# A change to a kernel

A Trainium2 kernel in raw Bass. Each change is traced through the code before it is run; then its result is given, and at the end why.

## The inputs

From the reference program:

~~~python
kernel_name = 'mk_adaln_d1_jaxref_r4_376f7b'
~~~

The reference program's inputs, by name, type and shape:

~~~text
L0_attn_x: float32 [1, 2048, 512]
L0_attn_Q_w: float32 [16, 512, 128]
L0_attn_Q_b: float32 [16, 128]
L0_attn_K_w: float32 [16, 512, 128]
L0_attn_K_b: float32 [16, 128]
L0_attn_V_w: float32 [16, 512, 128]
L0_attn_V_b: float32 [16, 128]
L0_attn_O_w: float32 [16, 128, 512]
L0_attn_O_b: float32 [512]
L0_ffn_Wr: float32 [512, 64]
L0_ffn_router_bias: float32 [64]
L0_ffn_Wg: float32 [64, 512, 128]
L0_ffn_Wu: float32 [64, 512, 128]
L0_ffn_Wd: float32 [64, 128, 512]
L0_ffn_Sg: float32 [2, 512, 512]
L0_ffn_Su: float32 [2, 512, 512]
L0_ffn_Sd: float32 [2, 512, 512]
L0_c: float32 [1, 512]
L0_wmod: float32 [512, 3072]
~~~

## The kernel

This version passes the check below. Parts that the changes do not touch are left out, as marked.

~~~python
from contextlib import ExitStack
import numpy as np
import concourse.bass as bass
from concourse import mybir
F32 = mybir.dt.float32
F32R = mybir.dt.float32r
BF16 = mybir.dt.bfloat16
F16 = mybir.dt.float16
I32 = mybir.dt.int32
U32 = mybir.dt.uint32
ALU = mybir.AluOpType
ACT = mybir.ActivationFunctionType
AX_X = mybir.AxisListType.X
P = 128
class SbufMap:
    def __init__(self, nc, at):
        self.nc, self.at = nc, at
    def place(self, name, shape, dtype):
        size = int(np.prod(shape[1:])) * (2 if dtype in (BF16, F16) else 4)
        t = self.nc.alloc_sbuf_tensor_at(name, list(shape), dtype, offset=self.at)
        self.at += (size + 31) // 32 * 32
        return t
def adaln_block(nc, x, Q_w, Q_b, K_w, K_b, V_w, V_b, O_w, O_b, Wr, router_bias, Wg, Wu, Wd, Sg, Su, Sd,
                c_in, wmod, out):
    _, S, D = x.shape
# ... lines 26 to 31 left out
    DC = D // P
    QB = S // 512
    TB = 4
# ... lines 35 to 44 left out
    with ExitStack() as ctx:
        def sem(name):
            return ctx.enter_context(nc.semaphore(name))
        def bank(name):
            return ctx.enter_context(nc.psum_tensor(name, [P, 512], F32))
        STRIPS, GENS, PTS = 4, 3, 4
        PSCALE = 2.0 ** 14
        strip = [bank(f"strip{i}") for i in range(STRIPS)]
        gen = [bank(f"gen{i}") for i in range(GENS)]
        pv = bank("pv")
        base = (nc.sbuf_base + 63) // 64 * 64
        keep = SbufMap(nc, base)
        ident = keep.place("ident", [P, P], F32)
        causal = keep.place("causal", [P, TB * P], BF16)
        modT = keep.place("modT", [P, 6 * DC], F32)
# ... lines 60 to 88 left out
        a = SbufMap(nc, keep.at)
# ... lines 90 to 119 left out
        raw = [a.place(f"w{n}_raw", [P, DC, P], F32) for n in "qkv"]
        kqv_at = a.at
        kT_hi = a.place("kT_hi", [P, S], F16)
        kT_lo = a.place("kT_lo", [P, S], F16)
        qT_hi = a.place("qT_hi", [P, 512], F16)
        qT_lo = a.place("qT_lo", [P, 512], F16)
        n1.append(a.place("n1_1", [P, TB, D], F32))
        assert a.at <= kqv_at + 2 * (S + 512) * 4
        a.at = v16_at = kqv_at + 2 * (S + 512) * 4
        v16 = a.place("v16", [P, QB, 2, TB, P], F16)
        vT16 = a.place("vT16", [P, 2, 512], F16)
        at_f = a.place("at_f", [P, 512], F32)
        a.at += DC * P * 2
        exps_at = a.at
        exps = a.place("exps", [P, TB, S], F32)
        halves_at = a.at
        p_hi16 = a.place("p_hi16", [P, QB, TB, 512], F16)
        p_lo16 = a.place("p_lo16", [P, QB, TB, 512], F16)
        pT_at = a.at
        pT = a.place("pT", [P, PTS, 2, TB, TB, P], F16)
        spare_at = a.at
        assert a.at <= nc.sbuf_usable_end, a.at
        pre = SbufMap(nc, halves_at)
        wmod_a = pre.place("wmod_a", [P, DC, 2 * D], F32)
        wmod_b = pre.place("wmod_b", [P, DC, 2 * D], F32)
        assert pre.at <= pT_at, pre.at
        x_sb = SbufMap(nc, pT_at).place("x_sb", [P, NT, D], F32)
        HH = TB
        AUS, AFS = 4, 2
        WOS = len(raw)
        assert H == QB * DC and D == 512
        wo = SbufMap(nc, hT_at).place("wo", [P, H, 2, D], F32R)
        assert hT_at + H * 2 * D * 4 <= w_at
        def wo_part(part, hd):
            return wo[:, (hd + H // 2) % H, part, :]
        def wo_raw(hd):
            return raw[hd % WOS][:].rearrange("p c d -> p (c d)")
        EARLY = 6
        a_early = SbufMap(nc, w_at).place("a_early", [P, EARLY, HH, P], F32)
        gob = SbufMap(nc, kqv_at - D * 4).place("gob", [P, D], F32)
        o = SbufMap(nc, kqv_at)
        a_hi, a_lo = [], []
        for i in range(AUS):
            a_hi.append(o.place(f"a_hi{i}", [P, HH, P], F32R))
            a_lo.append(o.place(f"a_lo{i}", [P, HH, P], F32R))
        a_f = o.place("a_f", [P, AFS, HH, P], F32)
        assert o.at <= v16_at, o.at
        acc = SbufMap(nc, pT_at).place("acc", [P, NT, D], F32)
        assert spare_at - pT_at >= NT * D * 4
        h2T_hi = SbufMap(nc, halves_at).place("h2T_hi", [P, DC, S], F32R)
        h2T_lo = SbufMap(nc, exps_at).place("h2T_lo", [P, DC, S], F32R)
        assert exps_at + DC * S * 4 <= halves_at
        assert halves_at + DC * S * 4 <= pT_at
        EX = 4
        GATHS = 4
        f = SbufMap(nc, w_at)
# ... lines 176 to 178 left out
        s_raw = [SbufMap(nc, kqv_at - 3 * D * 4).place("s_raw0", [P, 3, D], F32)]
        assert f.at <= kqv_at - 3 * D * 4
        s_hi, s_lo = [None] * 3, [None] * 3
        f = SbufMap(nc, kqv_at)
# ... lines 183 to 187 left out
        f = SbufMap(nc, v16_at)
# ... lines 189 to 192 left out
        f = SbufMap(nc, hT_at)
# ... lines 194 to 199 left out
        tok_hot = SbufMap(nc, logitsT_at).place("tok_hot", [P, TOPK, NT // 2, E], F16)
        yb_at = f.at
        yb = f.place("yb", [P, EX, D], F32)
        slot_hot = SbufMap(nc, yb_at).place("slot_hot", [P, TOPK, NT // 2, CAP], F16)
# ... lines 204 to 221 left out
        assert f.at <= w_at, (f.at, w_at)
        xb_at = f.at
        xb = f.place("xb", [P, EX, D], F32)
        s_raw.append(f.place("s_raw1", [P, 3, D], F32))
        assert f.at <= kqv_at - 3 * D * 4
        r = SbufMap(nc, routed_experts_at)
        scores = r.place("scores", [P, NT, E], F32)
        onehot = [r.place(f"onehot{k}", [P, NT, E], BF16) for k in range(TOPK)]
        picked = r.place("picked", [P, NT, E], BF16)
        pos = r.place("pos", [P, NT // 2, E], F32)
        prod = r.place("prod", [P, NT, E], F32)
        r_stat = [r.place(f"r_stat{n}", [P, NT], F32) for n in range(4)]
        vals = r.place("vals", [P, NT, 8], F32)
        idx = r.place("idx", [P, NT, 8], U32)
        idx_f = r.place("idx_f", [P, NT, TOPK], F32)
        pos_k = r.place("pos_k", [P, NT, TOPK], F32)
        valid = r.place("valid", [P, NT, TOPK], F32)
        r_tmp = [r.place(f"r_tmp{n}", [P, NT, TOPK], F32) for n in range(2)]
        iota_i = r.place("iota_i", [P, CAP], I32)
        iota_f = r.place("iota_f", [P, CAP], F32)
        assert r.at <= experts_end, (r.at, experts_end)
        gath = [SbufMap(nc, at).place(f"gath{i}", [P, TOPK, D], F32) for i, at in enumerate(
            (yb_at, xb_at, routed_experts_at, routed_experts_at + TOPK * D * 4))]
        assert EX >= TOPK and 3 * EX >= 2 * TOPK and len(gath) == GATHS
        c_landed = sem("c_landed")
        mod_landed = [sem(f"mod_landed_{n}") for n in ("sa", "ca", "ga_sb", "cb_gb")]
        x_landed = [sem(f"x_landed{b}") for b in range(QB)]
        rows_landed, ob_landed = sem("rows_landed"), sem("ob_landed")
        raw_landed = [sem(f"raw_landed_{n}") for n in "qkv"]
        consts = sem("consts")
        c_step = sem("c_step")
        c_act = sem("c_act")
        mod_mm, mod_out = sem("mod_mm"), sem("mod_out")
        dve_step = sem("dve_step")
        pool_step = sem("pool_step")
        pool_waited, sp_waited, dve_waited = sem("pool_waited"), sem("sp_waited"), sem("dve_waited")
        tile_stat = sem("tile_stat")
        ln_stats, ln_rstd, ln_norm = sem("ln_stats"), sem("ln_rstd"), sem("ln_norm")
        ln_turned, ln_mod, ln_split = sem("ln_turned"), sem("ln_mod"), sem("ln_split")
        exps_clear = sem("exps_clear")
        w_step, w_split, bias_ready = sem("w_step"), sem("w_split"), sem("bias_ready")
        h_bounded, w_featured, abs_ready = sem("h_bounded"), sem("w_featured"), sem("abs_ready")
        sum_step, w_summed, w_bounds, bound_out = sem("sum_step"), sem("w_summed"), sem("w_bounds"), sem("bound_out")
        fac_step, fac_ready = sem("fac_step"), sem("fac_ready")
        cols_ready, at_scaled = sem("cols_ready"), sem("at_scaled")
        gen_done, gen_hi, gen_out = sem("gen_done"), sem("gen_hi"), sem("gen_out")
        strip_done, strip_out = sem("strip_done"), sem("strip_out")
        row_logits, row_probs = sem("row_logits"), sem("row_probs")
        rsum_scaled, rinv_ready = sem("rsum_scaled"), sem("rinv_ready")
        p_hi, p_lo = sem("p_hi"), sem("p_lo")
        p_turned = [sem(f"p_turned{i}") for i in range(PTS)]
# ... lines 273 to 309 left out
        def nth(kind, j, h):
            return h * NG + (G[kind, j] + 1)
        def bank_of(kind, j):
            return gen[G[kind, j] % GENS]
# ... lines 314 to 330 left out
        assert NG % GENS == 0 and NSTRIP % STRIPS == 0
# ... lines 332 to 342 left out
        def ln2_bank(b, ch):
            return strip[ch] if b < QB - 1 else gen[ch % 2]
# ... lines 345 to 349 left out
        EU = E // (len(MOE_CHUNKS) * QB)
# ... lines 351 to 358 left out
        GATE_UP, DOWNS = [(strip[3], gen[2])], [gen[1], pv]
        SUMS = [strip[2], pv, gen[0], gen[1]]
        GATE_UP_AFTER = GATE_UP + [(strip[0], strip[1])]
        e_turn, e_gateup, e_out = gen[0], strip[0:2], strip[2]
# ... lines 363 to 369 left out
        TABLES = {8: 0, 10: 1}
        block = ctx.enter_context(nc.Block())
        @block.sync
        def _(sp):
            def wait_alone(semaphore, value):
                sp.wait_ge(semaphore, value)
                sp.sem_inc(sp_waited, 1)
            sp.dma_start(c_col[:], c_in.rearrange("o (c p) -> p (o c)", p=P),
                         allow_slow_non_contiguous=True).then_inc(c_landed, 16)
            wm = wmod.rearrange("(c p) n -> p c n", p=P)
            xt = x.rearrange("o (t p) d -> p (o t) d", p=P)
            w_dram = [w.rearrange("h (c p) d -> h p c d", p=P) for w in (Q_w, K_w, V_w)]
            def load_x(b):
                sp.dma_start(x_sb[:, TB * b:TB * b + TB, :], xt[:, TB * b:TB * b + TB, :]).then_inc(x_landed[b], 16)
            for n, bias in enumerate((Q_b, K_b, V_b)):
                sp.dma_start(bias_rows[H * n:H * n + H, :], bias).then_inc(rows_landed, 16)
            for n in range(2):
                sp.dma_start(wmod_a[:, :, n * D:n * D + D], wm[:, :, n * D:n * D + D]).then_inc(mod_landed[n], 16)
            load_x(0)
            for n in range(3):
                sp.dma_start(raw[n][:], w_dram[n][0]).then_inc(raw_landed[n], 16)
            load_x(1)
            sp.dma_start(wmod_b[:], wm[:, :, 2 * D:4 * D]).then_inc(mod_landed[2], 16)
            load_x(2)
            load_x(3)
            sp.wait_ge(mod_mm, 3)
            sp.dma_start(wmod_a[:], wm[:, :, 4 * D:6 * D]).then_inc(mod_landed[3], 16)
            sp.wait_ge(abs_ready, 1)
            def load_weights(h):
                for n in range(3):
                    sp.wait_ge(w_featured, h * 3 + (n + 1))
                    sp.dma_start(raw[n][:], w_dram[n][bass.ds(h + 1, 1)].rearrange("o p c d -> (o p) c d")
                                 ).then_inc(raw_landed[n], 16)
            def turn_pair(h, j, r, g, part):
                rows = (p_hi16, p_lo16)[part][:, g, 2 * r:2 * r + 2, :].rearrange("p t c -> p (t c)")
                out = pT[:, slot_of(j, g), part, 2 * r:2 * r + 2].rearrange("p t k q -> p (t k) q")
                sp.dma_start_transpose(out, rows).then_inc(p_turned[slot_of(j, g)], 16)
            def turn_first_rows(h, j):
                wait_alone(p_hi, h * NT + (TB * j + 2))
                for g in range(j + 1):
                    wait_alone(pv_group, slot_free(groups_before(j) + g, h))
                    turn_pair(h, j, 0, g, 0)
                if j == 1:
                    turn_values(h, 1, h)
                wait_alone(p_lo, h * NT + (TB * j + 2))
                for g in range(min(j + 1, QB - 1)):
                    turn_pair(h, j, 0, g, 1)
            def turn_last_rows(h, j):
                wait_alone(p_hi, h * NT + (TB * j + 4))
                for g in range(j + 1):
                    if g == QB - 1:
                        turn_pair(h, j, 0, g, 1)
                    turn_pair(h, j, 1, g, 0)
                    if g == 0:
                        wait_alone(p_lo, h * NT + (TB * j + 4))
                    turn_pair(h, j, 1, g, 1)
            def turn_values(h, j, ready):
                wait_alone(gen_out, nth("v", j, ready) + GENS)
                if j == 0 and not (isinstance(h, int) and h == 0):
                    wait_alone(pv_group, h * GROUPS + (groups_before(QB - 1) + 1))
                sp.dma_start_transpose(v16[:, j].rearrange("p n t d -> p (n t) d"), vT16[:].rearrange("p n c -> p (n c)")
                                       ).then_inc(v_turned, 16)
            def store_at(h, j):
                wait_alone(at_ready, h * QB + (j + 2))
                sp.dma_start(at_dram[bass.ds(h, 1), :, 512 * j:512 * j + 512].rearrange("o p s -> (o p) s"), at_f[:]
                             ).then_inc(at_stored, 16)
            def stage(h, j, prev, nxt):
                if j == 0:
                    turn_values(h, 0, h)
                turn_first_rows(h, j)
                turn_last_rows(h, j)
                if prev is not None:
                    store_at(*prev)
                if nxt is not None and nxt[1] > 1:
                    turn_values(*nxt, nxt[0])
            load_weights(0)
            stage(0, 0, None, (0, 1))
            with sp.Fori(0, H - 2) as h:
                load_weights(h + 1)
                for hh, j, prev, nxt in stages(h, False):
                    stage(hh, j, prev, nxt)
            for hh, j, prev, nxt in stages(H - 2, False):
                stage(hh, j, prev, nxt)
            def load_wo(hd):
                if hd < WOS:
                    sp.wait_ge(w_split, 3 * H)
                else:
                    sp.wait_ge(wo_split, hd - WOS + 1)
                sp.dma_start(wo_raw(hd), O_w[hd]).then_inc(wo_landed[hd % WOS], 16)
            for hd in range(3):
                load_wo(hd)
            turn_first_rows(H - 1, 1)
            for hd in range(3, 5):
                load_wo(hd)
            turn_last_rows(H - 1, 1)
            store_at(H - 1, 0)
            turn_values(H - 1, 2, H - 1)
            for hd in range(5, 8):
                load_wo(hd)
            turn_first_rows(H - 1, 2)
            for hd in range(8, 10):
# ... lines 471 to 507 left out
            sp.wait_ge(gen_done, nth("v", j, h))
# ... lines 509 to 552 left out
            def load_expert(i, e):
                for dst, src in ((wg_sb, wg_dram), (wu_sb, wu_dram)):
                    sp.dma_start(dst[:, i, :, :], src[bass.ds(e, 1)].rearrange("o p c h -> (o p) c h")
# ... lines 556 to 567 left out
            for first, last in ((0, half), (half, E // EX - 1)):
                if first == half:
                    load_chunk(7)
                with sp.Fori(first, last) as g:
# ... lines 572 to 584 left out
        def _(pool):
            steps = [0]
            def link(ins):
                steps[0] += 1
                ins.then_inc(pool_step, 1)
                pool.wait_ge(pool_step, steps[0])
            def wait_alone(semaphore, value):
                pool.wait_ge(semaphore, value)
                pool.sem_inc(pool_waited, 1)
# ... lines 594 to 602 left out
            def ln_scales(base, b):
                pool.wait_ge(ln_stats, base + TB * b + TB)
                tiles = slice(TB * b, TB * b + TB)
                link(nc.gpsimd.tensor_scalar(veps[:, tiles], meanvar[:, tiles, 1], EPS, None, ALU.add))
# ... lines 607 to 633 left out
            def prepare(h):
# ... lines 635 to 644 left out
                nc.gpsimd.tensor_tensor(w_pair[:], w_abs[:, :, 0:2, :], w_abs[:, :, 2:4, :], ALU.add).then_inc(sum_step, 1)
                wait_alone(sum_step, h * 3 - 4)
                nc.gpsimd.tensor_tensor(w_one[:], w_pair[:, :, 0, :], w_pair[:, :, 1, :], ALU.add).then_inc(sum_step, 1)
                wait_alone(sum_step, h * 3 - 3)
                wait_alone(w_bounds, h)
                nc.gpsimd.tensor_tensor(w_sum[:], w_one[:], b_diag[:], ALU.add).then_inc(w_summed, 1)
            def split_weights(h):
                wait_alone(gen_done, nth("v", QB - 1, h - 1))
# ... lines 653 to 661 left out
            pool.wait_ge(mod_out, 1)
# ... lines 663 to 686 left out
            def gate(rows):
                sign, size = h_tmp[:, 0, :], h_tmp[:, 1, :]
                link(nc.gpsimd.tensor_scalar(sign, rows, 0.0, 2.0, ALU.is_ge, ALU.mult))
                link(nc.gpsimd.tensor_scalar(sign, sign, -1.0, None, ALU.add))
# ... lines 691 to 694 left out
            pool.wait_ge(mod_out, 4)
# ... lines 696 to 701 left out
            for hd in range(H):
                pool.wait_ge(gen_done, nth("v", 0 if hd < H // 2 else QB - 1, H - 1))
# ... lines 704 to 711 left out
            for i in range(NT):
                pool.wait_ge(xo_landed[i // TB], 16)
                nc.gpsimd.tensor_tensor(acc[:, i, :], acc[:, i, :], gob[:], ALU.add).then_inc(resid, 1)
# ... lines 715 to 757 left out
        def _(act):
            act.wait_ge(c_landed, 16)
            nc.scalar.activation(c_exp[:], c_col[:], ACT.Exp, scale=-1.0).then_inc(c_act, 1)
            def ln_modulate(b, ch):
                act.wait_ge(ln_turned, DC * b + ch + 1)
                if b >= 1:
                    act.wait_ge(ln_split, DC * (b - 1) + ch + 1)
                nc.scalar.activation(hT_hi[:, ch, 512 * b:512 * b + 512], strip[ch][:], ACT.Identity,
                                     bias=mod_shift[:, ch:ch + 1], scale=mod_scale[:, ch:ch + 1])
                nc.scalar.activation(h_tmp[:, ch, :], strip[ch][:], ACT.Identity,
                                     bias=mod_shift[:, ch:ch + 1], scale=mod_scale[:, ch:ch + 1]).then_inc(ln_mod, 1)
# ... lines 769 to 772 left out
            def take_gate(n):
                act.wait_ge(mod_mm, (4, 6)[n])
                nc.scalar.activation((ga_bc, gb_bc)[n][:], (pv, gen[2])[n][:], ACT.Copy).then_inc(mod_out, 1)
# ... lines 776 to 781 left out
            def gen_hi_of(kind, j, h):
                act.wait_ge(gen_done, nth(kind, j, h))
# ... lines 784 to 800 left out
            def probs_hi(h, j, prev, t):
                if t == 0 and prev is not None:
                    for g in range(min(j, prev[1]) + 1):
                        act.wait_ge(p_turned[slot_of(prev[1], g)], slot_turned(prev[1], g, prev[0]))
                act.wait_ge(rinv_ready, h * NT + (TB * j + t + 1))
                row = exps[:, t, 0:512 * (j + 1)].rearrange("p (g c) -> p g c", c=512)
                nc.scalar.activation(p_hi16[:, 0:j + 1, t, :], row, ACT.Copy, scale=rinv[:, t:t + 1]).then_inc(p_hi, 1)
            def attended(h, j):
# ... lines 809 to 811 left out
                nc.scalar.activation(at_f[:], pv[:], ACT.Identity, bias=at_bias[:, 0:1], scale=at_scale[:, 0:1]
# ... lines 813 to 819 left out
            def stage(h, j, prev, nxt, ahead=None):
                exp_row(h, j, 0)
                exp_row(h, j, 1)
                if j == 0:
# ... lines 824 to 827 left out
                    for t in range(TB):
                        probs_hi(h, j, prev, t)
                else:
                    probs_hi(h, j, prev, 0)
                    probs_hi(h, j, prev, 1)
                    exp_row(h, j, 2)
                    exp_row(h, j, 3)
                    probs_hi(h, j, prev, 2)
                    probs_hi(h, j, prev, 3)
# ... lines 837 to 848 left out
                act.wait_ge(raw_landed[n], 16)
                ins = nc.scalar.activation(w_abs[:, n], raw[n][:], ACT.Abs)
            ins.then_inc(abs_ready, 1)
            act.sem_inc(at_ready, 1)
            act.sem_inc(at_stored, 16)
            act.wait_ge(mod_out, 2)
            ln_modulate(0, 0)
            ln_modulate(0, 1)
            ln_modulate(0, 2)
            first_hi(0)
            ln_modulate(0, 3)
            first_hi(1)
            first_hi(2)
            take_gate(0)
            gen_hi_of("q", 0, 0)
            ln_modulate(1, 0)
            ln_modulate(1, 1)
            gen_hi_of("k", 0, 0)
            ln_modulate(1, 2)
            ln_modulate(1, 3)
            gen_hi_of("v", 0, 0)
            act.wait_ge(w_bounds, 1)
            weight_sizes(1)
# ... lines 872 to 885 stand in the diff
                for hh, j, prev, nxt in stages(h, False):
                    stage(hh, j, prev, nxt, h + 2)
            for hh, j, prev, nxt in stages(H - 2, False):
                stage(hh, j, prev, nxt)
            for hh, j, prev, nxt in stages(H - 1, True)[0:2]:
                stage(hh, j, prev, nxt)
            def take_a(u):
                if u < EARLY:
                    act.wait_ge(a_early_landed[u], 16)
                else:
                    act.wait_ge(a_landed[u % AFS], 16 * ((u - EARLY) // AFS + 1))
                if u >= AUS:
                    act.wait_ge(a_used, u - AUS + 1)
                nc.scalar.activation(a_hi[u % AUS][:], a_rows(u), ACT.Copy).then_inc(a_hi_ready, 1)
            h, j, prev = H - 1, QB - 1, (H - 1, QB - 2)
            exp_row(h, j, 0)
            exp_row(h, j, 1)
            probs_hi(h, j, prev, 0)
            probs_hi(h, j, prev, 1)
            exp_row(h, j, 2)
            exp_row(h, j, 3)
            take_a(0)
            take_a(1)
            probs_hi(h, j, prev, 2)
            take_a(2)
            probs_hi(h, j, prev, 3)
# ... lines 912 to 925 left out
            def ln2_mod(b, ch):
# ... lines 927 to 931 left out
                nc.scalar.activation(h2T_hi[:, ch, 512 * b:512 * b + 512], src[:], ACT.Identity,
                                     bias=modT[:, 3 * DC + ch:3 * DC + ch + 1], scale=scale_b[:, ch:ch + 1])
                nc.scalar.activation(h2_tmp[:], src[:], ACT.Identity,
                                     bias=modT[:, 3 * DC + ch:3 * DC + ch + 1], scale=scale_b[:, ch:ch + 1]
# ... lines 936 to 968 left out
            def shared_units(first, pairs, gate_up, chunks, beside):
                for step, (c, b) in enumerate(pairs):
                    n = first + step
# ... lines 972 to 981 left out
            def expert_T(e, i):
                act.wait_ge(xb_turned, e + (EX + 1))
                for ch in range(DC):
                    ins = nc.scalar.activation(xbT[:, i % 2, P * ch:P * ch + P], e_turn[:, P * ch:P * ch + P],
                                               ACT.Identity, bias=modT[:, 3 * DC + ch:3 * DC + ch + 1],
# ... lines 987 to 991 left out
            act.sem_inc(xbT_ready, 1)
            for m, c in enumerate(MOE_CHUNKS):
                split_chunk_hi(c + 1)
                with act.Fori(0, QB) as b:
                    first = b * EU + m * QB * EU
                    n = b + (UNIT_MOE + m * QB)
                    expert_T(first, 0)
                    shared_silu(n, 0, GATE_UP[0][0])
                    for i in range(EU):
                        if i + 1 < EU:
                            expert_T(first + (i + 1), i + 1)
                        expert_silu(first + i, i)
# ... lines 1004 to 1009 left out
        def _(dve):
            steps = [0]
            def link(ins):
                steps[0] += 1
                ins.then_inc(dve_step, 1)
                dve.wait_ge(dve_step, steps[0])
            dve.wait_ge(c_act, 1)
            link(nc.vector.tensor_scalar(c_sig[:], c_exp[:], 1.0, None, ALU.add))
            link(nc.vector.reciprocal(c_sig[:], c_sig[:]))
            link(nc.vector.tensor_tensor(sc_col[:], c_col[:], c_sig[:], ALU.mult))
            nc.vector.tensor_copy(sc_bc[:], sc_col[:].unsqueeze(2).to_broadcast([P, DC, P])).then_inc(c_step, 1)
            def ln_stat(base, b, rows):
                for t in range(TB * b, TB * b + TB):
                    ins = nc.vector.bn_stats(stats[:, t, :], rows[:, t, :])
                    if t < TB * b + TB - 1:
                        steps[0] += 1
                        ins.then_inc(dve_step, 1)
                    else:
                        link(ins)
                for t in range(TB * b, TB * b + TB):
                    nc.vector.bn_aggr(meanvar[:, t, :], stats[:, t, :]).then_inc(ln_stats, 1)
            def ln_normalise(base, b, rows, dst):
                dve.wait_ge(ln_rstd, base // TB + b + 1)
                dve.wait_ge(ln_stats, base + TB * b + TB)
                for t in range(TB):
                    i = TB * b + t
                    nc.vector.tensor_scalar(dst[:, t, :], rows[:, i, :], meanvar[:, i, 0:1], rstd[:, i:i + 1],
                                            ALU.subtract, ALU.mult).then_inc(ln_norm, 1)
            def columns(first, src):
                tmp = mod_tmp[:].rearrange("p (c d) -> p c d", c=DC)
# ... lines 1040 to 1048 stand in the diff
                if kind == "q":
                    ins = nc.vector.scalar_tensor_tensor(qT_lo[:], src[:], cols_now[:, BIAS_Q:BIAS_Q + 1], qT_hi[:], ALU.add,
                                                         ALU.subtract)
                elif kind == "k":
                    cols = slice(512 * j, 512 * j + 512)
                    ins = nc.vector.scalar_tensor_tensor(kT_lo[:, cols], src[:], cols_now[:, BIAS_K:BIAS_K + 1], kT_hi[:, cols],
                                                         ALU.add, ALU.subtract)
                else:
                    ins = nc.vector.tensor_tensor(vT16[:, 1, :], src[:], vT16[:, 0, :], ALU.subtract)
                ins.then_inc(gen_out, 1)
            def wait_alone(semaphore, value):
                dve.wait_ge(semaphore, value)
                dve.sem_inc(dve_waited, 1)
            def take_bounds(h, src):
                wait_alone(w_bounds, h + 1)
                nc.vector.tensor_reduce(most[:], src, AX_X, ALU.max).then_inc(bound_out, 1)
            def factors(h):
                wait_alone(bound_out, h + 1)
                nc.vector.tensor_scalar(bound[:], most[:], 1.0 / W_TOP, 1e-15, ALU.mult, ALU.add).then_inc(fac_step, 1)
                wait_alone(bias_ready, h + 1)
                nc.vector.tensor_copy(cols_next[:, BIAS_V:BIAS_V + 1], bias_now[:, 2:3])
                wait_alone(fac_step, h * FAC_STEPS + 1)
                wait_alone(w_split, h * 3)
# ... lines 1072 to 1083 left out
            def score_row(h, j, t):
                if j == 1:
                    dve.wait_ge(p_lo, h * NT + (t + 1))
                for ch in range(j + 1):
# ... lines 1088 to 1094 left out
                    else:
                        wait_alone(strip_done, h * NSTRIP + (u + 1))
                        nc.vector.tensor_tensor_reduce(exps[:, t, 512 * ch:512 * ch + w], strip[u % STRIPS][:, 0:w],
                                                       causal[:, TB * P - w:TB * P], 1.0, -3e38, ALU.add, ALU.max,
# ... lines 1099 to 1109 left out
            def probs_lo(h, j, t):
                dve.wait_ge(p_hi, h * NT + (TB * j + t + 1))
                row = exps[:, t, 0:512 * (j + 1)].rearrange("p (g c) -> p g c", c=512)
                nc.vector.scalar_tensor_tensor(p_lo16[:, 0:j + 1, t, :], row, rinv[:, t:t + 1], p_hi16[:, 0:j + 1, t, :],
                                               ALU.mult, ALU.subtract).then_inc(p_lo, 1)
            def stage(h, j, nxt, ahead=True):
# ... lines 1116 to 1125 left out
                if j == 0:
# ... lines 1127 to 1130 left out
                    probs_lo(h, j, 0)
                    probs_lo(h, j, 1)
                else:
                    probs_lo(h, j, 0)
                    row_inverse(h, j, 2)
                    probs_lo(h, j, 1)
# ... lines 1137 to 1139 left out
                probs_lo(h, j, 2)
                probs_lo(h, j, 3)
# ... lines 1142 to 1151 left out
            def ln_stat_of(b):
                dve.wait_ge(x_landed[b], 16)
                ln_stat(0, b, x_sb)
            bounds = strip[STRIPS - 1][:, 0:3 * P].rearrange("p (n d) -> p n d", n=3)
            def normalise_x(b):
                if b >= 2:
                    dve.wait_ge(ln_turned, DC * (b - 2) + DC)
                ln_normalise(0, b, x_sb, n1[b % 2])
            dve.wait_ge(mod_mm, 1)
            link(nc.vector.tensor_copy(biasT[:], pv[:, 0:3 * H]))
            nc.vector.scalar_tensor_tensor(sizesT[:], biasT[:], -1.0, biasT[:], ALU.mult, ALU.max).then_inc(mod_out, 1)
            dve.wait_ge(mod_mm, 2)
            columns(0, gen[0])
            ln_stat_of(0)
            dve.wait_ge(mod_mm, 3)
            columns(DC, gen[1])
            link(nc.vector.tensor_scalar(scale_a[:], modT[:, DC:2 * DC], 1.0, None, ALU.add))
            link(nc.vector.scalar_tensor_tensor(h_most[:], scale_a[:], -1.0, scale_a[:], ALU.mult, ALU.max))
            link(nc.vector.scalar_tensor_tensor(shift_most[:], modT[:, 0:DC], -1.0, modT[:, 0:DC], ALU.mult, ALU.max))
            link(nc.vector.scalar_tensor_tensor(h_bound[:], h_most[:], float(D) ** 0.5, shift_most[:], ALU.mult, ALU.add))
            link(nc.vector.tensor_scalar(h_bound[:], h_bound[:], 1e-30, None, ALU.max))
            nc.vector.tensor_copy(h_rows[:], h_bound[:].unsqueeze(2).to_broadcast([P, DC, P])).then_inc(h_bounded, 1)
            link(nc.vector.reciprocal(h_part[:], h_bound[:]))
            nc.vector.scalar_tensor_tensor(mod_scale[:], h_part[:], H_TOP, scale_a[:], ALU.mult, ALU.mult)
            link(nc.vector.scalar_tensor_tensor(mod_shift[:], h_part[:], H_TOP, modT[:, 0:DC], ALU.mult, ALU.mult))
            dve.sem_inc(mod_out, 1)
            dve.sem_inc(gen_out, GENS)
            dve.sem_inc(at_scaled, 2)
            normalise_x(0)
            take_bounds(0, gen[2][:, 0:3 * P].rearrange("p (n d) -> p n d", n=3))
            factors(0)
            take_columns(0)
            ln_stat_of(1)
            def first_lo(n):
                dve.wait_ge(w_step, n + 1)
                nc.vector.scalar_tensor_tensor(w_lo_t[n][:], w_f[n][:], fac[:, n:n + 1], w_hi_t[n][:], ALU.mult,
                                               ALU.subtract).then_inc(w_split, 1)
            first_lo(0)
            first_lo(1)
            normalise_x(1)
            first_lo(2)
            dve.wait_ge(mod_mm, 5)
            columns(3 * DC, gen[1])
            dve.sem_inc(c_step, 1)
# ... lines 1196 to 1201 stand in the diff
            dve.sem_inc(pv_group, GROUPS)
            score_row(0, 0, 0)
            score_row(0, 0, 1)
            row_inverse(0, 0, 0)
# ... lines 1206 to 1226 stand in the diff
            for hh, j, prev, nxt in stages(H - 2, False):
                stage(hh, j, nxt, ahead=False)
            for hh, j, prev, nxt in stages(H - 1, True)[0:2]:
                stage(hh, j, nxt)
            def ln2_lo(b, ch):
                dve.wait_ge(ln_mod, NT + DC * b + ch + 1)
                cols = slice(512 * b, 512 * b + 512)
                nc.vector.tensor_tensor(h2T_lo[:, ch, cols], h2_tmp[:], h2T_hi[:, ch, cols].bitcast(F32),
                                        ALU.subtract).then_inc(ln_split, 1)
            def ln_tile_stat(t):
                nc.vector.bn_stats(stats[:, t, :], acc[:, t, :]).then_inc(tile_stat, 1)
            def ln_means(b):
                dve.wait_ge(tile_stat, TB * b + TB)
                for t in range(TB * b, TB * b + TB):
                    nc.vector.bn_aggr(meanvar[:, t, :], stats[:, t, :]).then_inc(ln_stats, 1)
            def ln2_rows(b):
                if b >= 1:
                    dve.wait_ge(n2_stored, 16 * b)
                    dve.wait_ge(ln_turned, NT + DC * b)
                ln_normalise(NT, b, acc, n2[:, 0])
            def scale_chunk(c):
                buf, use = raw_of(c)
# ... lines 1249 to 1261 left out
            def out_tile(i):
# ... lines 1263 to 1267 left out
                nc.vector.tensor_tensor(o_tmp[:], gen[i % GENS][:], ga_bc[:], ALU.mult).then_inc(o_out, 1)
                dve.wait_ge(o_out, i + 1)
                dve.wait_ge(resid, i + 1)
                nc.vector.tensor_tensor(acc[:, i, :], o_tmp[:], acc[:, i, :], ALU.add).then_inc(o_summed, 1)
# ... lines 1272 to 1279 left out
            probs_lo(h, j, 0)
            row_inverse(h, j, 2)
            probs_lo(h, j, 1)
# ... lines 1283 to 1285 left out
            probs_lo(h, j, 2)
            split_a(2)
            probs_lo(h, j, 3)
# ... lines 1289 to 1325 left out
            def shared_out(o, tile, src):
                dve.wait_ge(down_done, o + 1)
                row = acc[:, bass.ds(tile, 1), :].rearrange("p o d -> p (o d)")
                nc.vector.tensor_tensor(row, src[:], row, ALU.add).then_inc(down_out, 1)
            def shared_units(first, outs, pairs, gate_up, chunks, beside):
                ends = max(c for c, b in pairs)
                for step, (c, b) in enumerate(pairs + [(None, None)]):
                    done = pairs[step - 1][1] if step >= 1 and pairs[step - 1][0] == ends else None
                    n = first + step
# ... lines 1335 to 1355 left out
            def route_scores(s):
# ... lines 1357 to 1359 left out
                link(nc.vector.tensor_tensor(scores[:, m], in_bank(s), rb_bc[:].unsqueeze(1).to_broadcast([P, half, E]),
                                             ALU.add))
                link(nc.vector.tensor_reduce(mx[:, m], scores[:, m], AX_X, ALU.max))
                nc.vector.tensor_tensor(prod[:, m], scores[:, m], wide(mx, s), ALU.subtract).then_inc(r_shift, 1)
            def route_best(s):
                m = tiles_of(s)
                dve.wait_ge(r_exp, s + 1)
                link(nc.vector.tensor_reduce(total[:, m], scores[:, m], AX_X, ALU.add))
# ... lines 1368 to 1373 left out
            def route_experts(s):
# ... lines 1375 to 1386 left out
                dve.sem_inc(experts_known, 1)
            def route_pick(s):
                m = tiles_of(s)
                link(nc.vector.tensor_tensor(picked[:, m], onehot[0][:, m], onehot[1][:, m], ALU.add))
                link(nc.vector.tensor_tensor(picked[:, m], picked[:, m], onehot[2][:, m], ALU.add))
                nc.vector.tensor_tensor(picked[:, m], picked[:, m], onehot[3][:, m], ALU.add).then_inc(picked_ready, 1)
                link(nc.vector.tensor_reduce(total[:, m], vals[:, m, 0:TOPK], AX_X, ALU.add))
# ... lines 1394 to 1396 left out
            def route_place(s, picks=(0, 1)):
# ... lines 1398 to 1401 left out
                for k in picks:
                    link(nc.vector.tensor_tensor(prod[:, m], onehot[k][:, m], pos[:], ALU.mult))
                    link(nc.vector.tensor_reduce(pos_k[:, m, k], prod[:, m], AX_X, ALU.add))
# ... lines 1405 to 1411 left out
            def route_rows(s):
# ... lines 1413 to 1416 left out
                link(nc.vector.scalar_tensor_tensor(t1[:, m], idx_f[:, m], float(CAP), t0[:, m], ALU.mult, ALU.add))
# ... lines 1418 to 1428 left out
            dve.sem_inc(xb_turned, EX)
            dve.sem_inc(yb_ready, EX)
            dve.sem_inc(gath_free, GATHS)
            for i in range(EX):
                dve.sem_inc(yb_stored[i], 16)
# ... lines 1434 to 1442 left out
            for m, c in enumerate(MOE_CHUNKS):
                scale_chunk(c + 1)
                split_chunk_lo(c + 1)
                with dve.Fori(0, QB) as b:
                    first = b * EU + m * QB * EU
# ... lines 1448 to 1450 left out
                    for i in range(EU):
                        expert_mult(first + i, i)
# ... lines 1453 to 1456 left out
                        if i >= 1:
                            expert_out(first + (i - 1), i - 1, use + (i - 1) // EX)
# ... lines 1459 to 1462 left out
                    expert_out(first + (EU - 1), EU - 1, use + (EU - 1) // EX)
            def combine_beside(step):
# ... lines 1465 to 1467 left out
                for t in COMBINE[step]:
                    for k in range(TOPK):
                        if k % 2 == 0:
                            dve.wait_ge(g_landed[t % GATHS][k // 2], (t // GATHS + 1) * 32)
                        link(nc.vector.scalar_tensor_tensor(acc[:, t, :], gath[t % GATHS][:, k, :], w_top[:, t, k:k + 1],
                                                            acc[:, t, :], ALU.mult, ALU.add))
                    dve.sem_inc(combined, 1)
                    dve.sem_inc(gath_free, 1)
# ... lines 1476 to 1480 left out
        def _(pe):
# ... lines 1482 to 1485 left out
            def mod_rows(o, rows):
                for ch in range(DC):
                    last = nc.tensor.matmul(o[:], sc_bc[:, ch, :], rows[:, ch, :], start=ch == 0, stop=ch == DC - 1)
                last.then_inc(mod_mm, 1)
            def ln_turn(b):
                for ch in range(DC):
                    if b >= 1:
                        pe.wait_ge(ln_mod, DC * (b - 1) + ch + 1)
                    if b == 2:
                        pe.wait_ge(strip_out, STRIPS + ch + 1)
                    for t in range(TB):
                        if ch == 0:
                            pe.wait_ge(ln_norm, TB * b + t + 1)
                        last = nc.tensor.transpose(strip[ch][:, P * t:P * t + P], n1[b % 2][:, t, P * ch:P * ch + P],
                                                   ident[:])
                    last.then_inc(ln_turned, 1)
            def project(kind, j, h):
                n = "qkv".index(kind)
                pe.wait_ge(gen_out, nth(kind, j, h))
                o = bank_of(kind, j)
                if kind == "q":
                    pe.wait_ge(ln_split, DC * (j + 1))
                if j == 0:
                    pe.wait_ge(w_split, h * 3 + (n + 1))
                for ch in range(DC):
                    cols = slice(512 * j, 512 * j + 512)
                    last = matmul3(o[:], w_hi_t[n][:, ch, :], w_lo_t[n][:, ch, :],
                                   hT_hi[:, ch, cols], hT_lo[:, ch, cols], ch == 0, ch == DC - 1)
                last.then_inc(gen_done, 1)
# ... lines 1515 to 1518 left out
            def score(h, j, bounds=True):
                pe.wait_ge(gen_out, nth("k", j, h) + GENS)
                for n, (t, ch, w) in enumerate(score_units(j)):
                    u = strips_before(j) + n
                    if j == 1 and n == STRIPS - 1 and bounds:
                        pe.wait_ge(bound_out, h + 2)
# ... lines 1525 to 1530 left out
            def sum_values(h, j):
                pe.wait_ge(at_ready, h * QB + (j + 1))
                pe.wait_ge(v_turned, h * (16 * QB) + 16 * (j + 1))
                for g in range(j + 1):
                    slot = slot_of(j, g)
                    pe.wait_ge(p_turned[slot], slot_turned(j, g, h))
                    for kt in range(TB):
                        t0 = kt if g == j else 0
                        out = pv[:, P * t0:512].rearrange("p (t q) -> p t q", q=P)
# ... lines 1540 to 1555 left out
            def stage(h, j, prev, nxt, bounds=True, ahead=True):
                score(h, j, bounds)
                if j == 0:
                    project("q", *reversed(nxt))
                    project("k", *reversed(nxt))
# ... lines 1561 to 1564 left out
                if nxt is not None:
                    hn, jn = nxt
                    if j > 0:
                        project("q", jn, hn)
                        project("k", jn, hn)
                    project("v", jn, hn)
            pe.wait_ge(consts, 4)
            pe.wait_ge(rows_landed, 48)
            nc.tensor.transpose(pv[:, 0:3 * H], bias_rows[:], ident[0:3 * H, 0:3 * H]).then_inc(mod_mm, 1)
            pe.wait_ge(c_step, 1)
            pe.wait_ge(mod_landed[0], 16)
            mod_rows(gen[0], wmod_a[:, :, 0:D])
            pe.wait_ge(mod_landed[1], 16)
            mod_rows(gen[1], wmod_a[:, :, D:2 * D])
            pe.wait_ge(h_bounded, 1)
            pe.wait_ge(abs_ready, 1)
            for ch in range(DC):
                nc.tensor.matmul(gen[2][:, 0:3 * P].rearrange("p (n d) -> p n d", n=3), h_rows[:, ch, :],
                                 w_abs[:, :, ch, :], start=ch == 0, stop=False)
            pe.wait_ge(w_summed, 1)
            nc.tensor.matmul(gen[2][:, 0:3 * P], ones_w[:], w_sum[:].rearrange("p n d -> p (n d)"), start=False,
                             stop=True).then_inc(w_bounds, 1)
            ln_turn(0)
            pe.wait_ge(mod_landed[2], 16)
            pe.wait_ge(mod_out, 1)
            mod_rows(pv, wmod_b[:, :, 0:D])
            mod_rows(gen[1], wmod_b[:, :, D:2 * D])
            project("q", 0, 0)
            ln_turn(1)
            pe.wait_ge(c_step, 2)
            project("k", 0, 0)
            pe.wait_ge(bound_out, 1)
            project("v", 0, 0)
            pe.wait_ge(ln_mod, 2 * DC)
            score(0, 0)
            project("q", 1, 0)
            pe.wait_ge(mod_out, 3)
            pe.wait_ge(abs_ready, 2)
            for ch in range(DC):
                nc.tensor.matmul(pv[:, 0:3 * P].rearrange("p (n d) -> p n d", n=3), ones_w[:], w_abs[:, :, ch, :],
                                 start=ch == 0, stop=False)
            weight_bounds(1, pv, False)
# ... lines 1607 to 1619 stand in the diff
                for hh, j, prev, nxt in stages(h, False):
                    stage(hh, j, prev, nxt)
            for hh, j, prev, nxt in stages(H - 2, False):
                stage(hh, j, prev, nxt, ahead=False)
            for hh, j, prev, nxt in stages(H - 1, True):
                stage(hh, j, prev, nxt, bounds=False)
            pe.wait_ge(gen_out, NG * H + GENS)
            for i in range(NT):
                if i == 2:
                    sum_values(H - 1, QB - 1)
                if i >= GENS:
                    pe.wait_ge(o_out, i - GENS + 1)
                for hd in range(H):
                    u = TU * i + hd // HH
                    if hd % HH == 0:
                        pe.wait_ge(a_split, u + 1)
                    if i == 0:
                        pe.wait_ge(wo_split, hd + 1)
                    last = matmul3(gen[i % GENS][:], a_hi[u % AUS][:, hd % HH, :], a_lo[u % AUS][:, hd % HH, :],
                                   wo_part(0, hd), wo_part(1, hd), hd == 0, hd == H - 1)
                    if hd % HH == HH - 1:
                        last.then_inc(a_used, 1)
                b = i // TB
# ... lines 1643 to 1668 left out
            def places(s):
# ... lines 1670 to 1673 left out
                for j in range(half * s + half - 1):
                    first = max(j + 1, half * s)
                    n = half * s + half - first
                    last = nc.tensor.matmul(strip[s][:, E * (first - half * s):512]
# ... lines 1678 to 1697 left out
            def shared_down(n, c, t, buf, dst, start, stop):
# ... lines 1699 to 1701 left out
                return matmul3(dst[:], hs_hi[:, buf, tok], hs_lo[:, buf, tok], s_hi[c % 3][:, DOWN, :],
                               s_lo[c % 3][:, DOWN, :], start, stop)
            def shared_units(first, outs, pairs, gate_up, beside):
# ... lines 1705 to 1715 left out
                for step, (c, b) in enumerate(pairs + [(None, None)]):
                    n = first + step
# ... lines 1718 to 1778 left out
            for m, c in enumerate(MOE_CHUNKS):
                pe.wait_ge(sw_split, c + 1)
                with pe.Fori(0, QB) as b:
                    first = b * EU + m * QB * EU
# ... lines 1783 to 1785 left out
                    expert_turn(first, 0, use)
                    pe.wait_ge(silu_done, n)
                    gate_or_up(GATE_UP[0][0], GATE, c, b).then_inc(gate_done, 1)
                    for i in range(EU):
                        if i + 1 < EU:
                            expert_turn(first + (i + 1), i + 1, use + (i + 1) // EX)
                        expert_gate_up(first + i, i, use + i // EX)
# ... lines 1793 to 1795 left out
                        if i >= 1:
                            expert_down(first + (i - 1), i - 1)
# ... lines 1798 to 1801 left out
                    expert_down(first + (EU - 1), EU - 1)
# ... lines 1803 to 1822 left out
~~~

## The check

Each version is built for the chip and then run in the instruction-level simulator with its race detector on. The run must end, and the outputs must be finite and agree with the reference within bounds. A version can fail by a data race, a semaphore race, a deadlock, NaN or inf, wrong values, a read of memory that it has not written, or a refusal by the build. The simulator fills memory that was never written with NaN and refuses most reads of bytes that still belong to an earlier tile.

## Change 1, to the kernel above

~~~diff
--- before.py
+++ after.py
@@ -872,14 +872,14 @@
             for t in range(TB):
                 exp_row(0, 0, t)
             gen_hi_of("q", 1, 0)
+            for t in range(TB):
+                probs_hi(0, 0, None, t)
             take_gate(1)
+            for ch in range(DC):
+                ln_modulate(2, ch)
             gen_hi_of("k", 1, 0)
             for ch in range(DC):
-                ln_modulate(2, ch)
-            for ch in range(DC):
                 ln_modulate(3, ch)
-            for t in range(TB):
-                probs_hi(0, 0, None, t)
             take_at_scale(0)
             gen_hi_of("v", 1, 0)
             with act.Fori(0, H - 2) as h:
@@ -1040,9 +1040,6 @@
                 link(nc.vector.tensor_tensor(tmp, src[:].rearrange("p (c d) -> p c d", c=DC),
                                              ident[:].unsqueeze(1).to_broadcast([P, DC, P]), ALU.mult))
                 link(nc.vector.tensor_reduce(modT[:, first:first + DC], tmp, AX_X, ALU.add))
-            def scale_of(first, dst):
-                link(nc.vector.tensor_scalar(dst[:], modT[:, first:first + DC], 1.0, None, ALU.add))
-                dve.sem_inc(mod_out, 1)
             def gen_out_of(kind, j, h):
                 src = bank_of(kind, j)
                 dve.wait_ge(gen_hi, nth(kind, j, h))
@@ -1196,6 +1193,7 @@
             ln_stat_of(2)
             gen_out_of("q", 0, 0)
             gen_out_of("k", 0, 0)
+            ln_stat_of(3)
             gen_out_of("v", 0, 0)
             dve.wait_ge(exps_clear, TB - 1)
             dve.sem_inc(strip_out, STRIPS)
@@ -1206,21 +1204,20 @@
             score_row(0, 0, 2)
             row_inverse(0, 0, 1)
             score_row(0, 0, 3)
-            normalise_x(2)
             row_inverse(0, 0, 2)
             row_inverse(0, 0, 3)
+            normalise_x(2)
             take_bounds(1, pv[:, 0:3 * P].rearrange("p (n d) -> p n d", n=3))
-            ln_stat_of(3)
             gen_out_of("q", 1, 0)
+            normalise_x(3)
+            for t in range(TB):
+                probs_lo(0, 0, t)
             gen_out_of("k", 1, 0)
             factors(1)
-            normalise_x(3)
             dve.wait_ge(mod_mm, 7)
             columns(4 * DC, pv)
             link(nc.vector.tensor_scalar(scale_b[:], modT[:, 4 * DC:5 * DC], 1.0, None, ALU.add))
             dve.sem_inc(c_step, 1)
-            for t in range(TB):
-                probs_lo(0, 0, t)
             with dve.Fori(0, H - 2) as h:
                 for hh, j, prev, nxt in stages(h, False):
                     stage(hh, j, nxt)
@@ -1607,13 +1604,13 @@
             pe.wait_ge(mod_landed[3], 16)
             pe.wait_ge(gen_out, nth("v", 0, 0) + GENS)
             mod_rows(gen[2], wmod_a[:, :, D:2 * D])
+            ln_turn(2)
             project("k", 1, 0)
-            ln_turn(2)
+            ln_turn(3)
             pe.wait_ge(bound_out, 2)
             mod_rows(pv, wmod_a[:, :, 0:D])
             pe.wait_ge(mod_out, 4)
             project("v", 1, 0)
-            ln_turn(3)
             pe.wait_ge(c_step, 3)
             pe.wait_ge(ln_mod, QB * DC)
             with pe.Fori(0, H - 2) as h:
~~~

### Trace

1. Hunks in order.
   - ACT: the four `probs_hi(0, 0, None, t)` (write `p_hi16`, increment `p_hi`) move from after `ln_modulate(3, ch)` to just after `gen_hi_of("q", 1, 0)`. `ln_modulate(2, ch)` moves ahead of `gen_hi_of("k", 1, 0)`.
   - DVE: `scale_of` is deleted.
   - DVE: `ln_stat_of(3)` moves before `gen_out_of("v", 0, 0)`.
   - DVE: `normalise_x(2)` moves after the row inverses. `normalise_x(3)` and the four `probs_lo` (write `p_lo16`) move ahead of `gen_out_of("k", 1, 0)`.
   - PE: `ln_turn(2)` moves before `project("k", 1, 0)`, and `ln_turn(3)` moves before `mod_rows(pv, wmod_a[:, :, 0:D])`.

2. `scale_of`: is its `mod_out` increment missed? Printed increments are `sizesT` 1, `dve.sem_inc(mod_out, 1)` 2, `take_gate(0)` 3 and `take_gate(1)` 4. The largest printed wait is `pe.wait_ge(mod_out, 4)`. `scale_a` and `scale_b` are computed inline, and no printed line calls the helper.

3. `ln_stat_of(3)` earlier: it waits `x_landed[3]`, whose load SP issues before its `mod_mm` 3 wait. Nothing there depends on v0, so no cycle arises.

4. Does the PE/DVE/ACT order still progress? `ln_turn(2)` needs `ln_mod` 5..8, `strip_out` 5..8 and `ln_norm` 9..12. DVE gives the score rows, then `normalise_x(2)`, which needs `ln_turned` 4. `ln_turn(3)` needs `ln_mod` 9..12 from ACT's block 2, which sits behind `take_gate(1)` on `mod_mm` 6. PE issues that sixth group, `mod_rows(gen[2], ...)`, before `ln_turn(2)`. It also needs `ln_norm` 13..16 from `normalise_x(3)`, which needs `ln_turned` 8, already given by `ln_turn(1)`. DVE's `gen_out_of("q", 1, 0)` needs ACT's q1 high half, which precedes the probabilities. No cycle appears in the printed lines; the Pool order is left out.

5. Does `pT` overwrite live `x_sb`? Both start at `pT_at`. One `pT` slot is 2·4·4·128·2 = 8192 bytes, equal to four `x_sb` tiles of 2048 bytes, so a slot covers one block of x. The early `p_hi` lets SP transpose stage (0,0). If `slot_of(0, 0)` is 0, that covers only block 0, already normalised before any score. The definition is left out, so this point carries no finding.

6. What else lies under the moved writes? `p_hi16` is placed at `halves_at`, and `wmod_a` is also placed at `halves_at` through `pre`. `p_hi16` is [P,4,4,512] F16, 16384 bytes per partition. `wmod_a` is [P,4,1024] F32, also 16384 bytes. `p_lo16` therefore covers `wmod_b`.

7. `probs_hi(0, 0, None, t)` writes `p_hi16[:, 0:1, t, :]`: 1024 bytes at t·1024, so four trips cover bytes 0..4095. Chunk 0 of `wmod_a` is 1024·4 = 4096 bytes, exactly the same range. The second load, `sp.dma_start(wmod_a[:], wm[:, :, 4 * D:6 * D])`, fills it. PE then reads `rows[:, 0, :]` in `mod_rows(gen[2], wmod_a[:, :, D:2 * D])` (bytes 2048..4095) and in `mod_rows(pv, wmod_a[:, :, 0:D])` (bytes 0..2047).

8. What ordered these before? `probs_hi` followed `ln_modulate(3, ch)`, which waits `ln_turned` 13..16. `ln_turn(3)` stood on PE after both `mod_rows` and after `mod_out` 4. That chain ended the `wmod_a` reads first.

9. What orders them now? `probs_hi` with `prev` None waits only `rinv_ready` t+1. The matching `row_inverse` calls precede `take_bounds(1, ...)` on DVE. PE issues the `pv` `mod_rows` only after `bound_out` 2, which `take_bounds(1)` gives. Thus `rinv_ready` cannot depend on that read having finished. The ACT calls in front, `exp_row` and q1's high half, likewise feed what precedes or is independent of `mod_mm` 7. No edge runs from `mod_mm` 7, or even 6, to the ACT write, since `take_gate(1)` is now behind it. No printed PE wait on `p_hi` orders the reverse direction either. The Trainium skill's overview page states that engines run in parallel and synchronise only through semaphores, so this is an unordered write and read of SBUF.

10. The DMA filling `wmod_a` may have the same gap: ACT no longer waits on anything behind PE's wait on `mod_landed[3]` before writing those bytes.

11. `probs_lo` on `wmod_b`: its reads give `mod_mm` 4 and 5. DVE waited `mod_mm` 5 before `columns(3 * DC, gen[1])`, earlier in its queue, so that overlap closes.

12. Weighing: the printed order contains no cycle. Bytes 0..4095 of `wmod_a` are written by ACT without ordering against PE reads. Corrupted gate or modulation values could follow, but the detector should meet the missing edge first. The forecast is a data race on the `p_hi16`/`wmod_a` overlay.

Verdict before the run: it fails with a data race (chance of passing: 4 in 100).

### Result

The version failed with a data race.

~~~text
RaceCondition: Single-core race (core 0)
WRITE(p_hi16_123) without proper synchronization with prior op READ(wmod_a_126) which is PE instruction #120, but this WRITE is only synchronized with PE instructions through #114.
Prior Instruction I-5554 :  PE Matmult wait:S[gen_out]>=6 out=[dt.float32@gen2_set:[[512, 128], [1, 512]]] in=[dt.float32@wmod_a_126_set+512:[[4096, 128], [1, 512]], dt.float32@sc_bc_97_set:[[512, 128], [1, 128]]] start_tensor_calc=True stop_tensor_calc=False tile_size=(128, 128) tile_position=(0, 0) 
Current Instruction I-1936 : ACT Activation wait:S[rinv_ready]>=3 out=[dt.float16@p_hi16_123_set+1024:[[8192, 128], [1, 512]]] in=[dt.float32@exps_122_set+4096:[[8192, 128], [1, 512]], 0, dt.float32@rinv_70_set+2:[[4, 128], [1, 1]], 0] func=ActivationFunctionType.Copy  update:S[p_hi]++1
~~~

## Trying a fix

Steps 7 to 9 found this: ACT I-1936, waiting only `rinv_ready` 3, writes `p_hi16` at t=2 over `wmod_a` read by PE #120 (I-5554); ACT knows PE through #114. The write needs `mod_mm` 7, but after `ln_modulate(2, ch)`, which `ln_turn(3)` needs.

~~~diff
--- before.py
+++ after.py
@@ -873,10 +873,11 @@
                 exp_row(0, 0, t)
             gen_hi_of("q", 1, 0)
-            for t in range(TB):
-                probs_hi(0, 0, None, t)
             take_gate(1)
             for ch in range(DC):
                 ln_modulate(2, ch)
             gen_hi_of("k", 1, 0)
+            act.wait_ge(mod_mm, 7)
+            for t in range(TB):
+                probs_hi(0, 0, None, t)
             for ch in range(DC):
                 ln_modulate(3, ch)
~~~

`mod_mm` 7 ends both late `wmod_a` reads and, through `ln_turn(3)`, block 3's `x_sb` normalisation, so the early `pT` transposes are covered too. PE reaches 7 using `ln_mod` 12, `ln_norm` 16 and `bound_out` 2, all given before the ACT wait or DVE's `probs_lo`. The left-out Pool order could still close a cycle, and a second overlay could show; a pass is likely. Chance of passing: 82 in 100.

The patched version passed the check.

The pass confirms that the wait on `mod_mm` 7 closes the overlap without a deadlock. The patched version was not run on a chip, and no run tested one hunk alone. The patch cures the fault. It gives up the probabilities' place before `take_gate(1)`, `ln_modulate(2, ch)` and k1's high half, and puts `ln_modulate(3, ch)` behind the new wait. Before `gen_hi_of("k", 1, 0)`, the same wait would likely serve too.

## Why change 1 failed

When different engines use two buffers placed over the same bytes, a chain of semaphore waits must order the last use of those bytes through one before the first write of them through the other. Before the change, `ln_turned` 13..16 carried it for both reads, and the wait on `mod_mm` 6 in `take_gate(1)` already carried it for the read that the message names. The rule comes from the message and the code. The Trainium skill's overview says that unsynchronised access to the same memory is a real hazard. A chip could therefore multiply by overwritten weights (not run).

The trace in hindsight. Steps 7 to 9 decided it and hold. The message confirms the pair for the `gen[2]` product. The `pv` product and the DMA fill of step 10 are not named in the message, so the run confirms neither; the writes at t=0 and t=1 lie over that fill too and drew no report before the one at t=2. In the patched version `mod_mm` 7 covers both, since PE waits for the fill before it reads. Step 5 rested on the omitted `slot_of`, step 4 on an omitted Pool order, and step 9 partly on the omitted bodies of `exp_row` and `row_inverse`. For the patched version the pass settles the deadlock doubt of step 4 in the simulator only. The `x_sb` doubt of step 5 is closed there by order: `mod_mm` 7 follows `ln_turn(3)`, which waits `ln_norm` 16, so the `pT` transposes come after the last normalisation whichever slot they use.

To carry over. When a write is moved earlier on one engine, list every buffer placed over the same bytes and check that a wait still in front of the write covers the last earlier use of those bytes by another engine or a DMA, because the removed neighbours may have carried that order.
